# Harmonic feature embedding, product-key lookup with causal attention, Mamba and expert layers

A Trainium2 kernel in raw Bass, and a series of changes to it. Each change is traced through the code, then its result is given.

The tensor, scalar and vector engines run the same `schedule`, so the stages stand in one agreed order on their queues, and semaphores order the engines against each other. A batch has 32 units of tile and head. In each unit the vector engine weights the fetched rows, the tensor engine sums them with identity matmuls, and the scalar engine copies the sums to `k_now` and `val`; `turn_kT` later transposes a pair of heads into `kT`. `weave` places between these the steps of generators for routing, attention, the two scan directions and the experts. Routing fills a ring of eight tiles of row ids and weights, and `hand_over` copies one tile's ids to `ids_now`, from which its rows are fetched.

## The inputs

The reference program's inputs, by name, type and shape:

~~~text
x: int32 [8, 512]
itok_BS_0_23: int32 [8, 512]
itok_BS_0_11: int32 [8, 512]
itok_BS_0_30: int32 [8, 512]
L0_tok_hw: float32 [4, 3]
L0_tok_ph: float32 [4, 3]
L0_tok_W1: float32 [24, 128]
L0_tok_b1: float32 [128]
L0_tok_W2: float32 [128, 64]
L0_tok_b2: float32 [64]
L0_tok_gamma: float32 [64]
L0_tok_beta: float32 [64]
L0_tok_Wres: float32 [24, 64]
L0_tok_bres: float32 [64]
L0_ffn_Wq_pk: float32 [64, 512]
L0_ffn_pk_keys: float32 [2, 64, 8, 32]
L0_ffn_Wq: float32 [64, 512]
L0_ffn_keys_table: float32 [32768, 64]
L0_ffn_values_table: float32 [32768, 64]
L0_ffn_Wo: float32 [512, 64]
L1_attn_W_in: float32 [512, 64]
L1_attn_W_g: float32 [512, 512]
L1_attn_b_g: float32 [512]
L1_attn_W_xp_f: float32 [48, 128]
L1_attn_W_xp_b: float32 [48, 128]
L1_attn_W_dt_f: float32 [128, 16]
L1_attn_b_dt_f: float32 [128]
L1_attn_W_dt_b: float32 [128, 16]
L1_attn_b_dt_b: float32 [128]
L1_attn_A_log_f: float32 [128, 16]
L1_attn_A_log_b: float32 [128, 16]
L1_attn_D_f: float32 [128]
L1_attn_D_b: float32 [128]
L1_attn_W_out: float32 [64, 256]
L1_ffn_Wg: float32 [64, 8]
L1_ffn_bg: float32 [8]
L1_ffn_bias: float32 [8]
L1_ffn_W1: float32 [8, 64, 128]
L1_ffn_b1: float32 [8, 128]
L1_ffn_W2: float32 [8, 128, 64]
L1_ffn_b2: float32 [8, 64]
~~~

## The kernel

This version passes the check below. Parts that the changes do not touch are left out, as marked.

~~~python
from contextlib import ExitStack
import concourse.bass as bass
from concourse import mybir
ALU = mybir.AluOpType
ACT = mybir.ActivationFunctionType
AX = mybir.AxisListType
F32 = mybir.dt.float32
BF16 = mybir.dt.bfloat16
I32 = mybir.dt.int32
U32 = mybir.dt.uint32
P = 128
D = 64
B, S = 8, 512
TILES = B * S // P
TPB = S // P
EPS = 1e-5
HARM, NPER = 3, 4
FD = NPER * 2 * HARM
GROUPS = 4
GTOK = B * S // GROUPS
TWO_PI = 6.283185307179586
ROUND = 12582912.0
PI_A, PI_B, PI_C = 6.28125, 0.0019350051879882812, 3.019916050561733e-07
PI_MAX = 3.1415925
HEADS = 8
NKEY = 64
TOPK = 16
KDIM = 32
ROWS = 2 * HEADS
CAND = [TOPK // (a + 1) for a in range(TOPK)]
NCAND = sum(CAND)
WIDE = sum(1 for n in CAND if n > 1)
LOW = -3.0e38
SLOTS = 4
RING = 8
XRING = 4
FOLD = TOPK // 2
LOOKUP = 2
ROUTE_STEPS = 12
ROUTING_STEPS = 3 + TPB * ROUTE_STEPS
ATTEND_STEPS = HEADS + 5
GATES_STEPS, OUT_STEPS, EXPERTS_STEPS = 8, 2, 12
DI, NST, RANK = 128, 16, 16
DIRECTION_STEPS = NST + 6
CHUNK_STEPS = TILES // 2 + 4
CHUNKS_BETWEEN = (B - 2) // (TPB - 1)
FIRST_TOWER_STEPS = (B - 2) * CHUNK_STEPS + (TPB - 1) * ATTEND_STEPS
TOWER_STEPS = TPB * ATTEND_STEPS + GATES_STEPS + 2 * DIRECTION_STEPS + OUT_STEPS + EXPERTS_STEPS
ATANH = (2.0, 0.6666632294654846, 0.4002459645271301, 0.27965158224105835, 0.28157779574394226)
EXP, EDIM = 8, 128
def program(nc, A, out):
    ctx = ExitStack()
    with ctx:
        def sb(name, shape, dt=F32):
            return ctx.enter_context(nc.sbuf_tensor(name, shape, dt))
        def sem(name):
            return ctx.enter_context(nc.semaphore(name))
        bank = [ctx.enter_context(nc.psum_tensor(f"bank{i}", [P, 512], F32)) for i in range(8)]
        h = sb("h", [P, TILES, D])
        xT = sb("xT", [D, XRING * S])
        idf = sb("idf", [P, P])
        idb = sb("idb", [P, P], BF16)
        causal = sb("causal", [P, P], BF16)
        cand_no = sb("cand_no", [P, NCAND])
        head_base = sb("head_base", [P, HEADS, TOPK])
        exp_no = sb("exp_no", [P, EXP])
        ones = sb("ones", [1, P])
        spread3 = sb("spread3", [P, 2 * NST], BF16)
        w_feat = sb("w_feat", [P, 5 + 128 + D])
        tW1, tWres = w_feat[:, 5:5 + 128], w_feat[:, 5 + 128:]
        tW2 = sb("tW2", [128, D])
        tb1 = sb("tb1", [P, 1])
        trow = sb("trow", [P, 4, D])
        wqpk = sb("wqpk", [D, ROWS * KDIM])
        keys = sb("keys", [P, 4, 4 * NKEY])
        wq = sb("wq", [D, HEADS * D])
        wo = sb("wo", [P, 4, D])
        winT = sb("winT", [D, 4 * DI])
        wgT = sb("wgT", [P, 4, 4 * DI])
        bg_m = sb("bg_m", [P, 4])
        wxpT = sb("wxpT", [P, 2, P])
        wdtT = sb("wdtT", [RANK, 2, DI])
        bdt = sb("bdt", [P, 2])
        negA = sb("negA", [P, 2, NST])
        Dskip = sb("Dskip", [P, 2])
        woutT = sb("woutT", [P, 2, D])
        eWg = sb("eWg", [D, EXP])
        ebias = sb("ebias", [P, 2, EXP])
        eW1 = sb("eW1", [D, EXP, EDIM])
        eb1 = sb("eb1", [P, EXP])
# ... lines 91 to 141 left out
        def norm_set(tag):
            return dict(
                xc=sb(f"xc_{tag}", [P, TPB, D]), sq=sb(f"sq_{tag}", [P, TPB, D]),
                s=sb(f"s_{tag}", [P, TPB]), v=sb(f"v_{tag}", [P, TPB]), y0=sb(f"y0_{tag}", [P, TPB]),
                t=sb(f"t_{tag}", [P, TPB]), r=sb(f"r_{tag}", [P, TPB]), l=sb(f"l_{tag}", [P, TPB]))
        NR, NM = norm_set("r"), norm_set("m")
# ... lines 148 to 163 left out
        NE = []
# ... lines 165 to 175 left out
        loaded = sem("loaded")
        ids_in, w_feat_in = sem("ids_in"), sem("w_feat_in")
        consts = sem("consts")
        weights_zeroed = sem("weights_zeroed")
        angle_done, feat_done, scaled_feat = sem("angle_done"), sem("feat_done"), sem("scaled_feat")
        h1_ps, h1_sb, h2_ps, h2_read = sem("h1_ps"), sem("h1_sb"), sem("h2_ps"), sem("h2_read")
        t_var, t_rstd = sem("t_var"), sem("t_rstd")
        u_var, u_rstd, u_sq, u_rl2 = sem("u_var"), sem("u_rstd"), sem("u_sq"), sem("u_rl2")
        f_done, fT_ps, fT_sb = sem("f_done"), sem("fT_ps"), sem("fT_sb")
        mixed = sem("mixed")
        score_ps, score_exp, mix_sb = sem("score_ps"), sem("score_exp"), sem("mix_sb")
        mixT_ps, mixT_read, m_sq, m_rl2 = sem("mixT_ps"), sem("mixT_read"), sem("m_sq"), sem("m_rl2")
        r_var, r_rstd, r_x, r_xT_ps, r_xT = (sem("r_" + x) for x in ("var", "rstd", "x", "xT_ps", "xT"))
        q_ps, q_sb, sim_ps, sim_sb = sem("q_ps"), sem("q_sb"), sem("sim_ps"), sem("sim_sb")
        picked, shifted, exped, ids_ready = sem("picked"), sem("shifted"), sem("exped"), sem("ids_ready")
        landed = [sem(f"landed{i}") for i in range(SLOTS)]
        weighted, summed, kv_sb, kT_ps, kT_sb = (sem(x) for x in ("weighted", "summed", "kv_sb", "kT_ps", "kT_sb"))
        aq_ps, aq_sb = sem("aq_ps"), sem("aq_sb")
        a_s, a_max, a_exp, a_T, a_Tsb, a_o, a_norm = (sem("a_" + x) for x in ("s", "max", "exp", "T", "Tsb", "o", "norm"))
        ao_T, ao_sb, ao_ps, ao_h = sem("ao_T"), sem("ao_sb"), sem("ao_ps"), sem("ao_h")
        m_var, m_rstd, m_x, m_xT_ps, m_xT = (sem("m_" + x) for x in ("var", "rstd", "x", "xT_ps", "xT"))
        xz_ps, xz_sb, mean_in, gsh_ps, gsh_in, sig_e, act_in = (
            sem(x) for x in ("xz_ps", "xz_sb", "mean_in", "gsh_ps", "gsh_in", "sig_e", "act_in"))
        xd_ps, xd_sb, dt_ps, sp_e, dt_in = (sem(x) for x in ("xd_ps", "xd_sb", "dt_ps", "sp_e", "dt_in"))
        bc_in = sem("bc_in")
        B_ps, C_ps, dA_in, dBu_in, scanned, hC_in, y_ps = (
            sem(x) for x in ("B_ps", "C_ps", "dA_in", "dBu_in", "scanned", "hC_in", "y_ps"))
        y_in, m_out_ps, m_done = sem("y_in"), sem("m_out_ps"), sem("m_done")
        e_var, e_rstd, e_x, e_xT_ps, e_xT = (sem("e_" + x) for x in ("var", "rstd", "x", "xT_ps", "xT"))
        lg_ps, lg_read, top_d, top_e, hid_ps, hid_sb, y2_ps, y2_read, e_done = (
            sem(x) for x in ("lg_ps", "lg_read", "top_d", "top_e", "hid_ps", "hid_sb", "y2_ps", "y2_read", "e_done"))
        stored = sem("stored")
        block = ctx.enter_context(nc.Block())
        def count(n):
            return max(n, 0) if isinstance(n, int) else n
        def t_is(b, j, t):
            return isinstance(b, int) and b * TPB + j == t
        def folds(b):
            return isinstance(b, int) and b == 0
        def idle(steps):
            for _ in range(steps):
                yield
        def schedule(eng, all_tokens, hand_over, sums, route_norm, route, attend, gates, direction, mix_out, experts):
            weigh, add_up, turn_kT = sums
            def routing(b):
                yield from route_norm(b)
                for j in range(TPB):
                    yield from route(b * TPB + j)
            def tower(b, now=True):
                yield from attend(b - 1, TPB - 1, (ao_h, b * TPB - 1))
                yield from gates(b - 1)
                yield from direction(b - 1, 0, b * TPB)
                if now:
                    yield from attend(b, 0, (y_in, 2 * b - 1))
                yield from direction(b - 1, 1, b * TPB + now)
                yield from mix_out(b - 1)
                if now:
                    yield from attend(b, 1, (m_done, b))
                yield from experts(b - 1)
                if now:
                    yield from attend(b, 2, (y2_read, b * TPB))
            def first_tower():
                q = 2
                for i in range(TPB - 1):
                    for _ in range(CHUNKS_BETWEEN):
                        yield from all_tokens(q, (ao_h, i))
                        q += 1
                    yield from attend(0, i, (mixT_read, q))
            def weave(lines, u, units):
                for line, steps in lines:
                    for _ in range(steps * u // units, steps * (u + 1) // units):
                        next(line)
            def batch(b, *lines):
                units = TPB * HEADS
                for u in range(units):
                    j, hd = divmod(u, HEADS)
                    if u == 0 and not t_is(b, j, 0):
                        turn_kT(b - 1, TPB - 1, 3)
                    elif u > 0 and u % 2 == 0:
                        turn_kT(*((b, j, hd // 2 - 1) if hd > 0 else (b, j - 1, 3)))
                    weigh(b, j, hd)
                    weave(lines, u, units)
                    add_up(b, j, hd)
            def many(*stages):
                for stage in stages:
                    yield from stage
            for _ in all_tokens(0, (consts, 1)):
                pass
            lines = [(all_tokens(1, (consts, 1)), CHUNK_STEPS), (many(route_norm(0), route(0)), 3 + ROUTE_STEPS)]
            for u in range(CHUNK_STEPS):
                weave(lines, u, CHUNK_STEPS)
            hand_over(0, 0)
            batch(0, (first_tower(), FIRST_TOWER_STEPS),
                  (many(*(route(t) for t in range(1, TPB)), routing(1)), (TPB - 1) * ROUTE_STEPS + ROUTING_STEPS))
            with eng.Fori(1, B - 1) as b:
                batch(b, (tower(b), TOWER_STEPS), (routing(b + 1), ROUTING_STEPS))
            batch(B - 1, (tower(B - 1), TOWER_STEPS))
            turn_kT(B - 1, TPB - 1, 3)
            for _ in tower(B, now=False):
                pass
        settled = {}
        def settle(eng):
            if eng not in settled:
                settled[eng] = sem(f"settled{len(settled)}")
            eng.sem_inc(settled[eng], 1)
        def bc(ap, shape, axis):
            return ap.unsqueeze(axis).broadcast_to(shape)
        n_loads = []
        @block.sync
        def _(sp):
            def load(dst, src):
                sp.dma_start(dst, src).then_inc(loaded, 16)
                n_loads.append(1)
            sp.sem_inc(stored, 16)
            sp.dma_start(idsb, A["ids_by_feature"]).then_inc(ids_in, 16)
            sp.dma_start(w_feat[:], A["feature_weights"]).then_inc(w_feat_in, 16)
            load(tW2[:], A["L0_tok_W2"])
            load(tb1[:], A["L0_tok_b1"].unsqueeze(1))
            for i, name in enumerate(("L0_tok_b2", "L0_tok_gamma", "L0_tok_beta", "L0_tok_bres")):
                load(trow[:, i, :], bc(A[name], [P, D], 0))
            load(wqpk[:], A["L0_ffn_Wq_pk"])
            load(wq[:], A["L0_ffn_Wq"])
            load(wo[:], A["L0_ffn_Wo"].rearrange("(c p) n -> p c n", p=P))
            load(winT[:], A["W_inT"])
            load(wgT[:], A["W_gT"].rearrange("(c p) n -> p c n", p=P))
            load(bg_m[:], A["b_gT"])
            sp.wait_ge(weights_zeroed, 1)
            for d, s in enumerate("fb"):
                load(wxpT[:, d, 0:RANK], A["W_xpT_" + s][:, 0:RANK])
                for i in range(1, 4):
                    load(wxpT[:, d, 2 * NST * i:2 * NST * (i + 1)], A["W_xpT_" + s][:, RANK:RANK + 2 * NST])
                load(wdtT[:, d, :], A["W_dtT_" + s])
                load(bdt[:, d:d + 1], A["L1_attn_b_dt_" + s].unsqueeze(1))
                load(negA[:, d, :], A["L1_attn_A_log_" + s])
                load(Dskip[:, d:d + 1], A["L1_attn_D_" + s].unsqueeze(1))
            load(woutT[:], A["W_outT"].rearrange("(c p) n -> p c n", p=P))
            load(eWg[:], A["L1_ffn_Wg"])
            load(ebias[:, 0, :], bc(A["L1_ffn_bg"], [P, EXP], 0))
            load(ebias[:, 1, :], bc(A["L1_ffn_bias"], [P, EXP], 0))
            load(eW1[:], A["L1_ffn_W1"].rearrange("e d f -> d e f"))
            load(eb1[:], A["eb1T"])
            load(eW2[:], A["L1_ffn_W2"].rearrange("e f d -> f e d"))
            load(eb2[:], A["L1_ffn_b2"].rearrange("e d -> (e d)").unsqueeze(0))
# ... lines 319 to 327 left out
        LOADS = len(n_loads)
        @block.gpsimd
        def _(pool):
# ... lines 331 to 344 left out
            pool.iota(cand_no[:], pattern=[[1, NCAND]], base=0, channel_multiplier=0,
                      allow_small_or_imprecise_dtypes=True)
            pool.iota(exp_no[:], pattern=[[1, EXP]], base=0, channel_multiplier=0,
                      allow_small_or_imprecise_dtypes=True)
            pool.iota(head_base[:], pattern=[[NKEY * NKEY, HEADS], [0, TOPK]], base=0, channel_multiplier=0,
                      allow_small_or_imprecise_dtypes=True).then_inc(consts, 1)
            with pool.Fori(0, TILES // 2) as t2:
                for u in range(2):
# ... lines 353 to 364 left out
        def _(pe):
            mm = pe.matmul
            pe.wait_ge(consts, 1)
            def hidden(n):
                c, g = divmod(n, GROUPS)
                r = slice(32 * g, 32 * g + FD)
                pe.wait_ge(h1_sb, max(n - 1, 0))
                mm(bank[n % 2][:, :], tW1[r, :], feat[r, c * S:c * S + S], start=True, stop=True).then_inc(h1_ps, 1)
            pe.wait_ge(scaled_feat, 1)
            hidden(0)
            pe.wait_ge(loaded, 16 * LOADS)
            for n in range(2 * GROUPS):
# ... lines 377 to 382 left out
                for j in range(TPB):
                    ps = bank[2 + n % 2]
                    mm(ps[:, D * j:D * j + D], h1[:, n % 2, P * j:P * j + P], tW2[:], start=True, stop=True)
                    last = mm(ps[:, 256 + D * j:256 + D * j + D], feat[r, c * S + P * j:c * S + P * j + P], tWres[r, :],
                              start=True, stop=True)
                last.then_inc(h2_ps, 1)
            for q in range(B):
# ... lines 390 to 393 left out
                last.then_inc(fT_ps, 1)
            def all_tokens(q, free):
                n = q * TILES
                def scores(j):
                    pe.wait_ge(score_exp, max(n + j - 1, 0))
                    mm(bank[4 + j % 2][:, :], fT[:, P * j:P * j + P], fT[:, q * S:q * S + S],
                       start=True, stop=True).then_inc(score_ps, 1)
                pe.wait_ge(free[0], free[1])
                pe.wait_ge(fT_sb, B)
                scores(0)
                yield
                for j in range(TILES):
                    if j + 1 < TILES:
                        scores(j + 1)
                    pe.wait_ge(score_exp, n + j + 1)
                    mm(bank[7][0:D + 1, :], f1[:, j, :], esc[:, j % 2, :], start=(j == 0),
                       stop=(j == TILES - 1)).then_inc(mixed, 1)
                    if j % 2 == 1:
                        yield
                yield
                pe.wait_ge(mix_sb, q + 1)
                pe.wait_ge(mixT_read, q)
                for j in range(TPB):
                    last = pe.transpose(bank[6][:, (D + 1) * j:(D + 1) * (j + 1)], uT[:, P * j:P * j + P],
                                        idf[0:D + 1, 0:D + 1])
                last.then_inc(mixT_ps, 1)
                yield
                yield
            def turn_kT(b, j, c):
                p = (b * TPB + j) * 4 + c
                pe.wait_ge(kv_sb, 2 * p + 2)
                pe.transpose(bank[3][:, 0:P], k_now[:, P * c:P * c + P], idf[:]).then_inc(kT_ps, 1)
            def weigh(b, j, hd):
                pass
            def add_up(b, j, hd):
                m = (b * TPB + j) * HEADS + hd
                pe.wait_ge(weighted, m + 1)
                pe.wait_ge(kv_sb, count(m - 1))
                if hd % 2 == 1:
                    pe.wait_ge(kT_sb, count((b * TPB + j) * 4 + hd // 2))
                n = FOLD if folds(b) else TOPK
                for k in range(n):
                    last = mm(bank[3 * (hd % 2)][:, 0:2 * D], idf[:], rows[:, hd % SLOTS, k, :],
                              start=(k == 0), stop=(k == n - 1))
                last.then_inc(summed, 1)
            def route_norm(b):
                yield from idle(2)
                pe.wait_ge(r_x, b + 1)
                pe.wait_ge(sim_sb, b * TPB)
                settle(pe)
                for j in range(TPB):
                    last = pe.transpose(bank[1][0:D, P * j:P * j + P], NR["sq"][:, j, :], idf[:])
                last.then_inc(r_xT_ps, 1)
                yield
            def route(t):
                pe.wait_ge(r_xT, t // TPB + 1)
                pe.wait_ge(sim_sb, t)
                settle(pe)
                for c in range(4):
                    last = mm(bank[1][:, P * c:P * c + P], wqpk[:, P * c:P * c + P],
                              xT[:, bass.ds((t % (XRING * TPB)) * P, P)], start=True, stop=True)
                last.then_inc(q_ps, 1)
                yield
                pe.wait_ge(q_sb, t + 1)
                for c in range(4):
                    last = mm(bank[1 + c // 2][:, 256 * (c % 2):256 * (c % 2) + 256], qpkT[:, c, :], keys[:, c, :],
                              start=True, stop=True)
                last.then_inc(sim_ps, 1)
                yield from idle(ROUTE_STEPS - 1)
            def attend(b, i, free):
                par = b % 2
                t = b * TPB + i
                g = t * HEADS
                def scores(u):
                    pe.wait_ge(a_exp, count(g + u - 1))
                    ps = bank[4 + u % 2]
                    mm(ps[:, 0:P * (i + 1)], qz[:, u, :], kT[:, par, u // 2, 0:P * (i + 1)], start=True, stop=False)
                    mm(ps[:, P * i:P * i + P], idb[:], causal[:], start=False, stop=True).then_inc(a_s, 1)
                def turn_probs(u):
                    pe.wait_ge(a_exp, g + u + 1)
                    pe.wait_ge(a_Tsb, g + u)
                    for j in range(i + 1):
                        last = pe.transpose(bank[6][:, P * j:P * j + P], prob[:, u % 2, P * j:P * j + P], idf[:])
                    last.then_inc(a_T, 1)
                def mix_values(u):
                    pe.wait_ge(a_Tsb, g + u + 1)
                    pe.wait_ge(a_norm, g + u)
                    for j in range(i + 1):
                        last = mm(bank[7][:, 0:D], probT[:, u % 2, j, :], val[:, par, j, u, :],
                                  start=(j == 0), stop=(j == i))
                    last.then_inc(a_o, 1)
                pe.wait_ge(free[0], free[1])
                pe.wait_ge(kT_sb, 4 * t + 4)
                settle(pe)
                for c in range(4):
                    last = mm(bank[6][:, P * c:P * c + P], wq[:, P * c:P * c + P],
                              xT[:, bass.ds((t % (XRING * TPB)) * P, P)], start=True, stop=True)
                last.then_inc(aq_ps, 1)
                yield
                pe.wait_ge(aq_sb, t + 1)
                scores(0)
                yield
                for u in range(HEADS):
                    if u + 1 < HEADS:
                        scores(u + 1)
                    turn_probs(u)
                    if u > 0:
                        mix_values(u - 1)
                    yield
                mix_values(HEADS - 1)
                yield
                pe.wait_ge(a_norm, g + HEADS)
                for c in range(4):
                    last = pe.transpose(bank[6][:, P * c:P * c + P], o_now[:, P * c:P * c + P], idf[:])
                last.then_inc(ao_T, 1)
                yield
                pe.wait_ge(ao_sb, t + 1)
                for c in range(4):
                    last = mm(bank[7][:, 0:D], oT[:, c, :], wo[:, c, :], start=(c == 0), stop=(c == 3))
                last.then_inc(ao_ps, 1)
                yield
            def gates(b):
                yield from idle(2)
                pe.wait_ge(m_x, b + 1)
                settle(pe)
                for j in range(TPB):
                    last = pe.transpose(bank[4][0:D, P * j:P * j + P], NM["sq"][:, j, :], idf[:])
                last.then_inc(m_xT_ps, 1)
                yield
                pe.wait_ge(m_xT, b + 1)
                for c in range(4):
                    mm(bank[4 + (c + 1) % 4][:, :], winT[:, P * c:P * c + P], xt4, start=True,
                       stop=True).then_inc(xz_ps, 1)
                yield
                pe.wait_ge(mean_in, b + 1)
                for m in range(4):
                    for k in range(4):
                        last = mm(bank[5][:, m:m + 1], wgT[:, k, P * m:P * m + P], xmean[:, k:k + 1],
                                  start=(k == 0), stop=(k == 3))
                last.then_inc(gsh_ps, 1)
                yield from idle(GATES_STEPS - 4)
            def direction(b, d, tiles):
                m = b * 2 + d
                n0 = m * NST
                def spread_B(n):
                    if n >= 2:
                        pe.wait_ge(dBu_in, n0 + n - 1)
                    mm(bank[4 + 2 * (n % 2)][:, :], spread3[:, n:n + 1].broadcast_to([P, P]), bc3[:],
                       start=True, stop=True).then_inc(B_ps, 1)
                def spread_C(n):
                    if n >= 1:
                        pe.wait_ge(hC_in, n0 + n)
                    mm(bank[5][:, :], spread3[:, NST + n:NST + n + 1].broadcast_to([P, P]), bc3[:],
                       start=True, stop=True).then_inc(C_ps, 1)
                def add_y(n):
                    pe.wait_ge(hC_in, n0 + n + 1)
                    mm(bank[7][:, :], idf[:], hC[:, n % 2, :], start=(n == 0), stop=(n == NST - 1)).then_inc(y_ps, 1)
                pe.wait_ge(act_in, b + 1)
                mm(bank[6][:, :], wxpT[:, d, :], xz[:, 2 * d, :], start=True, stop=True).then_inc(xd_ps, 1)
                yield
                pe.wait_ge(ao_h, tiles)
                if d == 1:
                    pe.wait_ge(y_in, m)
                pe.wait_ge(xd_sb, m + 1)
                mm(bank[7][:, :], wdtT[:, d, :], dt_low, start=True, stop=True).then_inc(dt_ps, 1)
                yield
                yield
# ... lines 561 to 572 left out
                yield from idle(2)
            def mix_out(b):
                pe.wait_ge(y_in, 2 * b + 2)
                for j in range(TPB):
                    for d in range(2):
                        last = mm(bank[6][:, D * j:D * j + D], gate[:, 2 * d, P * j:P * j + P], woutT[:, d, :],
                                  start=(d == 0), stop=(d == 1))
                last.then_inc(m_out_ps, 1)
                yield from idle(OUT_STEPS)
            def experts(b):
                yield from idle(2)
                pe.wait_ge(e_x, b + 1)
# ... lines 585 to 590 left out
                for j in range(TPB):
                    last = mm(bank[5][:, EXP * j:EXP * j + EXP], xt4[:, P * j:P * j + P], eWg[:], start=True, stop=True)
                last.then_inc(lg_ps, 1)
                for e in range(EXP):
                    if e >= 2:
                        pe.wait_ge(hid_sb, EXP * b + e - 1)
                    mm(bank[6 + e % 2][:, :], eW1[:, e, :], xt4, start=True, stop=True).then_inc(hid_ps, 1)
                    if e % 2 == 1:
                        yield
                pe.wait_ge(lg_read, b + 1)
                pe.wait_ge(hid_sb, EXP * b + EXP)
                for j in range(TPB):
                    ps = bank[4 + j % 2]
                    if j >= 2:
                        pe.wait_ge(y2_read, TPB * b + j - 1)
                    mm(ps[:, :], ones[:], eb2[:], start=True, stop=False)
                    for e in range(EXP):
                        last = mm(ps[:, D * e:D * e + D], hid[:, e, P * j:P * j + P], eW2[:, e, :],
                                  start=False, stop=(e == EXP - 1))
                    last.then_inc(y2_ps, 1)
                    yield
                yield
            schedule(pe, all_tokens, lambda t, parity: None, (weigh, add_up, turn_kT), route_norm, route, attend, gates, direction, mix_out, experts)
        @block.scalar
        def _(act):
            ac = act.activation
            act.wait_ge(consts, 1)
            def rstd(N, done_v, done_r, n, scale=1.0):
                act.wait_ge(done_v, n + 1)
# ... lines 620 to 644 left out
            for q in range(B):
                act.wait_ge(fT_ps, q + 1)
                ac(fT[:, q * S:q * S + S], bank[q % 2][0:D, :], ACT.Copy).then_inc(fT_sb, 1)
            def all_tokens(q, free):
                n = q * TILES
                def expo(j):
                    act.wait_ge(score_ps, n + j + 1)
                    act.wait_ge(mixed, max(n + j - 1, 0))
                    ac(esc[:, j % 2, :], bank[4 + j % 2][:, :], ACT.Exp).then_inc(score_exp, 1)
                expo(0)
                yield
                for j in range(TILES):
                    if j + 1 < TILES:
                        expo(j + 1)
                    if j % 2 == 1:
                        yield
                act.wait_ge(mixed, n + TILES)
                act.wait_ge(mixT_ps, q)
                ac(uT, bank[7][0:D + 1, :], ACT.Copy).then_inc(mix_sb, 1)
                yield
                rstd(NM, m_sq, m_rl2, q, scale=2.0 ** 40)
                yield
                yield
            def turn_kT(b, j, c):
                p = (b * TPB + j) * 4 + c
                act.wait_ge(kT_ps, p + 1)
                ac(kT[:, b % 2, c, P * j:P * j + P], bank[3][:, 0:P], ACT.Copy).then_inc(kT_sb, 1)
            def weigh(b, j, hd):
                pass
            def add_up(b, j, hd):
                m = (b * TPB + j) * HEADS + hd
                ps = bank[3 * (hd % 2)]
                act.wait_ge(summed, SLOTS + m + 1)
                ac(k_now[:, D * hd:D * hd + D], ps[:, 0:D], ACT.Copy)
                ac(val[:, b % 2, j, hd, :], ps[:, D:2 * D], ACT.Copy).then_inc(kv_sb, 1)
            def route_norm(b):
                rstd(NR, r_var, r_rstd, b)
                yield from idle(2)
                act.wait_ge(r_xT_ps, b + 1)
                ac(xT[:, bass.ds((b % XRING) * S, S)], bank[1][0:D, :], ACT.Copy).then_inc(r_xT, 1)
                yield
            def route(t):
                act.wait_ge(q_ps, t + 1)
                ac(qpkT[:, :, :].rearrange("p c t -> p (c t)"), bank[1][:, :], ACT.Copy).then_inc(q_sb, 1)
                yield
                act.wait_ge(sim_ps, t + 1)
                act.wait_ge(picked, t)
                for i in range(2):
                    last = ac(sim[:, 8 * i:8 * i + 8, :].rearrange("p r k -> p (r k)"), bank[1 + i][:, :], ACT.Copy)
                last.then_inc(sim_sb, 1)
                yield from idle(5)
                act.wait_ge(shifted, t + 1)
                ac(shift[:], shift[:], ACT.Exp).then_inc(exped, 1)
                yield from idle(6)
            def attend(b, i, free):
                t = b * TPB + i
                g = t * HEADS
# ... lines 702 to 727 left out
                yield
            def gates(b):
                rstd(NM, m_var, m_rstd, b)
                yield from idle(2)
                act.wait_ge(m_xT_ps, b + 1)
                ac(xt4, bank[4][0:D, :], ACT.Copy).then_inc(m_xT, 1)
                yield
                for c in range(4):
                    act.wait_ge(xz_ps, 4 * b + c + 1)
                    ac(xz[:, c, :], bank[4 + (c + 1) % 4][:, :], ACT.Copy, accum_out=xsum[:, c:c + 1]).then_inc(xz_sb, 1)
                yield from idle(2)
                act.wait_ge(gsh_in, b + 1)
                for c in range(4):
                    last = ac(gate[:, c, :], xz[:, c, :], ACT.Exp, bias=ngsh[:, c:c + 1], scale=-1.0)
                last.then_inc(sig_e, 1)
                yield from idle(3)
            def direction(b, d, tiles):
                m = b * 2 + d
                n0 = m * NST
                def decay(n):
                    if n >= 2:
                        act.wait_ge(scanned, n0 + n - 1)
                    ac(dA[:, n % 2, :], dt[:], ACT.Exp, scale=negA[:, d, n:n + 1]).then_inc(dA_in, 1)
                act.wait_ge(xd_ps, m + 1)
                ac(bc3[:], bank[6][:, :], ACT.Copy)
                ac(dt_low, bank[6][0:RANK, :], ACT.Copy).then_inc(xd_sb, 1)
                yield
                act.wait_ge(dt_ps, m + 1)
                ac(sp_relu, bank[7][:, :], ACT.Relu, bias=bdt[:, d:d + 1])
                ac(sp_w, bank[7][:, :], ACT.Abs, bias=bdt[:, d:d + 1])
                act.drain()
                ac(sp_u, sp_w, ACT.Exp, scale=-1.0).then_inc(sp_e, 1)
                yield from idle(2)
                act.wait_ge(dt_in, m + 1)
                decay(0)
                yield
                for n in range(NST):
                    if n + 1 < NST:
                        decay(n + 1)
                    yield
                yield from idle(2)
            def mix_out(b):
                yield from idle(OUT_STEPS)
            def experts(b):
                rstd(NM, e_var, e_rstd, b)
                yield from idle(2)
                act.wait_ge(e_xT_ps, b + 1)
                ac(xt4, bank[4][0:D, :], ACT.Copy).then_inc(e_xT, 1)
                yield
                act.wait_ge(m_done, b + 1)
                for e in range(EXP):
                    act.wait_ge(hid_ps, EXP * b + e + 1)
                    ac(hid[:, e, :], bank[6 + e % 2][:, :], ACT.Relu, bias=eb1[:, e:e + 1]).then_inc(hid_sb, 1)
                    if e == 3:
                        act.wait_ge(top_d, b + 1)
                        ac(tw[:, 1, :], tw[:, 0, :], ACT.Exp).then_inc(top_e, 1)
                    if e % 2 == 1:
                        yield
                yield from idle(5)
            schedule(act, all_tokens, lambda t, parity: None, (weigh, add_up, turn_kT), route_norm, route, attend, gates, direction, mix_out, experts)
        @block.vector
        def _(dve):
            tt, ts, stt = dve.tensor_tensor, dve.tensor_scalar, dve.scalar_tensor_tensor
            def seq(*ops):
                for i, op in enumerate(ops):
                    last = op()
                    if i + 1 < len(ops):
                        dve.drain()
                return last
            def newton(N, v):
                return (lambda: tt(N["t"][:], N["y0"][:], N["y0"][:], ALU.mult),
                        lambda: tt(N["t"][:], N["t"][:], v, ALU.mult),
                        lambda: ts(N["t"][:], N["t"][:], -0.5, 1.5, ALU.mult, ALU.add),
# ... lines 801 to 809 left out
            def scaled(N, done_r, n):
                dve.wait_ge(done_r, n + 1)
                shape = [P, N["s"].shape[1], D]
                return seq(*newton(N, N["v"][:]),
                           lambda: tt(N["sq"][:], N["xc"][:], bc(N["r"][:], shape, 2), ALU.mult))
            dve.memset(fsum[:], 0.0).then_inc(summed, SLOTS)
            dve.wait_ge(consts, 1)
            dve.wait_ge(ids_in, 16)
            dve.wait_ge(w_feat_in, 16)
# ... lines 819 to 842 left out
            def unit_vectors(i):
                N = NE[i]
# ... lines 845 to 877 left out
            for _ in second:
                pass
            dve.memset(f1[:, :, D:D + 1], 1.0)
            for i in range(2):
# ... lines 882 to 887 left out
            dve.drain()
            def all_tokens(q, free):
                tile4 = slice(q * TPB, q * TPB + TPB)
                yield from idle(CHUNK_STEPS - 2)
                dve.wait_ge(mixT_ps, q + 1)
                mixT = bank[6][:, 0:TPB * (D + 1)].rearrange("p (j d) -> p j d", d=D + 1)
                seq(lambda: dve.reciprocal(tw[:, 0, :].unsqueeze(2), mixT[:, :, D:D + 1]),
                    lambda: ts(tw[:, 0, :], tw[:, 0, :], 1.0 - 0.8, None, ALU.mult),
                    lambda: tt(NM["xc"][:], mixT[:, :, 0:D], bc(tw[:, 0, :], [P, TPB, D], 2),
                               ALU.mult).then_inc(mixT_read, 1),
                    lambda: stt(out=NM["xc"][:], in0=f1[:, tile4, 0:D], scalar=0.8, in1=NM["xc"][:],
                                op0=ALU.mult, op1=ALU.add),
                    lambda: tt(NM["sq"][:], NM["xc"][:], NM["xc"][:], ALU.mult),
                    lambda: dve.tensor_reduce(NM["s"][:], NM["sq"][:], AX.X, ALU.add),
                    lambda: ts(NM["v"][:], NM["s"][:], 1e-24, None, ALU.max).then_inc(m_sq, 1))
                yield
                dve.wait_ge(m_rl2, q + 1)
                seq(lambda: ts(NM["y0"][:], NM["y0"][:], 2.0 ** 20, None, ALU.mult),
                    *newton(NM, NM["v"][:]),
                    lambda: tt(NM["xc"][:], NM["xc"][:], bc(NM["r"][:], [P, TPB, D], 2), ALU.mult),
                    lambda: tt(h[:, tile4, :], h[:, tile4, :], NM["xc"][:], ALU.add))
                dve.drain()
                yield
            def turn_kT(b, j, c):
                pass
            def add_up(b, j, hd):
                pass
            def hand_over(t, parity):
                dve.tensor_copy(ids_now[:, parity, :], ids_ring[:, t % RING, :]).then_inc(ids_ready, 1)
            def weigh(b, j, hd):
                t = b * TPB + j
                slot = hd % SLOTS
                if hd == (5 if t_is(b, j, 0) else 3) and not t_is(b, j, TILES - 1):
                    hand_over(t + 1, (j + 1) % 2)
                dve.wait_ge(landed[slot], 16 * TOPK * (t * (HEADS // SLOTS) + hd // SLOTS + 1))
                last = tt(rows[:, slot, :, :], rows[:, slot, :, :],
                          bc(w_ring[:, t % RING, TOPK * hd:TOPK * hd + TOPK], [P, TOPK, 2 * D], 2), ALU.mult)
                if folds(b):
                    dve.drain()
                    last = tt(rows[:, slot, 0:FOLD, :], rows[:, slot, 0:FOLD, :], rows[:, slot, FOLD:TOPK, :], ALU.add)
                last.then_inc(weighted, 1)
            def route_norm(b):
                dve.wait_ge(r_xT_ps, b)
                centre(NR, h[:, bass.ds(b * TPB, TPB), :], r_var)
                yield
                scaled(NR, r_rstd, b).then_inc(r_x, 1)
                yield
                yield
            def route(t):
                ring = t % RING
                yield from idle(2)
# ... lines 939 to 1013 left out
                yield
            def attend(b, i, free):
                t = b * TPB + i
                g = t * HEADS
                def row_max(u):
                    dve.wait_ge(a_s, g + u + 1)
                    dve.tensor_reduce(negmax[:, u % 2:u % 2 + 1], bank[4 + u % 2][:, 0:P * (i + 1)], AX.X, ALU.max,
                                      negate=True).then_inc(a_max, 1)
                def normalise(u):
                    dve.wait_ge(a_o, g + u + 1)
# ... lines 1024 to 1041 left out
                hi = h[:, t, :]
                tt(hi, hi, bank[7][:, 0:D], ALU.add).then_inc(ao_h, 1)
                dve.drain()
                yield
            def gates(b):
                tile4 = bass.ds(b * TPB, TPB)
                centre(NM, h[:, tile4, :], m_var)
                yield
                scaled(NM, m_rstd, b).then_inc(m_x, 1)
                yield from idle(3)
                dve.wait_ge(xz_sb, 4 * b + 4)
                ts(xmean[:], xsum[:], 1.0 / S, None, ALU.mult).then_inc(mean_in, 1)
                yield
                dve.wait_ge(gsh_ps, b + 1)
                seq(lambda: tt(gsh[:], bank[5][:, 0:4], bg_m[:], ALU.add),
                    lambda: ts(ngsh[:], gsh[:], -1.0, None, ALU.mult).then_inc(gsh_in, 1))
                yield
                dve.wait_ge(sig_e, b + 1)
                g2 = gate[:, :, :].rearrange("p c s -> p (c s)")
                seq(lambda: ts(g2, g2, 1.0, None, ALU.add),
                    lambda: dve.reciprocal(g2, g2))
                dve.drain()
                yield
                for c in (0, 2, 1, 3):
                    last = stt(out=xz[:, c, :], in0=xz[:, c, :], scalar=gsh[:, c:c + 1], in1=gate[:, c, :],
                               op0=ALU.add, op1=ALU.mult)
                last.then_inc(act_in, 1)
                dve.drain()
                yield
            def direction(b, d, tiles):
                m = b * 2 + d
                n0 = m * NST
# ... lines 1074 to 1112 left out
                seq(lambda: stt(out=xa, in0=xa, scalar=Dskip[:, d:d + 1], in1=bank[7][:, :], op0=ALU.mult,
                                op1=ALU.add),
                    lambda: tt(gate[:, 2 * d, :], xa, zs, ALU.mult).then_inc(y_in, 1))
                dve.drain()
                yield
            def mix_out(b):
                tile4 = bass.ds(b * TPB, TPB)
                yield
                dve.wait_ge(m_out_ps, b + 1)
                tt(h[:, tile4, :], h[:, tile4, :], bank[6][:, 0:TPB * D].rearrange("p (j d) -> p j d", d=D),
                   ALU.add).then_inc(m_done, 1)
                dve.drain()
                yield
            def experts(b):
                tile4 = bass.ds(b * TPB, TPB)
                centre(NM, h[:, tile4, :], e_var)
# ... lines 1129 to 1164 left out
                for j in range(TPB):
                    dve.wait_ge(y2_ps, TPB * b + j + 1)
                    mixv = gate[:, j, :].rearrange("p (e d) -> p e d", d=D)
                    tt(mixv, bank[4 + j % 2][:, :].rearrange("p (e d) -> p e d", d=D),
                       bc(comb[:, 0, j, :], [P, EXP, D], 2), ALU.mult).then_inc(y2_read, 1)
                    dve.drain()
                    dve.tensor_reduce(ymix[:, j, :], gate[:, j, :].rearrange("p (e d) -> p d e", d=D), AX.X, ALU.add)
# ... lines 1172 to 1177 left out
                yield
            schedule(dve, all_tokens, hand_over, (weigh, add_up, turn_kT), route_norm, route, attend, gates, direction, mix_out, experts)
def kernel(**inputs):
    import numpy as np
# ... lines 1182 to 1211 left out
    arrays = {k: np.ascontiguousarray(v) for k, v in arrays.items()}
    nc = bacc.Bacc("TRN2", target_bir_lowering=False, num_devices=1)
    A = {k: nc.dram_tensor("in_" + k, v.shape, mybir.dt.from_np(v.dtype), kind="ExternalInput").ap()
         for k, v in arrays.items()}
    out = nc.dram_tensor("out", (B, S, D), F32, kind="ExternalOutput").ap()
    program(nc, A, out)
    r = run_bass_kernel_spmd(nc, [{"in_" + k: v for k, v in arrays.items()}], core_ids=[0])
    return r.results[0]["out"]
~~~

## The check

Each version is built for the chip and then run in the instruction-level simulator with its race detector on. The run must end, and the outputs must be finite and agree with the reference within bounds. A version can fail by a data race (a PSUM bank conflict among them), a semaphore race, a deadlock, NaN or inf, wrong values, a read of memory that it has not written, or a refusal by the build. The simulator fills memory that was never written with NaN and refuses most reads of bytes that still belong to an earlier tile.

## Change 1, to the kernel above

~~~diff
--- before.py
+++ after.py
@@ -43,6 +43,7 @@
 DI, NST, RANK = 128, 16, 16
 DIRECTION_STEPS = NST + 6
 CHUNK_STEPS = TILES // 2 + 4
+CHUNK_AFTER = 6
 CHUNKS_BETWEEN = (B - 2) // (TPB - 1)
 FIRST_TOWER_STEPS = (B - 2) * CHUNK_STEPS + (TPB - 1) * ATTEND_STEPS
 TOWER_STEPS = TPB * ATTEND_STEPS + GATES_STEPS + 2 * DIRECTION_STEPS + OUT_STEPS + EXPERTS_STEPS
@@ -221,19 +222,22 @@
                 yield from route_norm(b)
                 for j in range(TPB):
                     yield from route(b * TPB + j)
-            def tower(b, now=True):
+            def mamba_experts(b):
+                yield from gates(b)
+                for d in range(2):
+                    yield from direction(b, d, (b + 1) * TPB)
+                yield from mix_out(b)
+                yield from experts(b)
+            def tower(b):
                 yield from attend(b - 1, TPB - 1, (ao_h, b * TPB - 1))
                 yield from gates(b - 1)
                 yield from direction(b - 1, 0, b * TPB)
-                if now:
-                    yield from attend(b, 0, (y_in, 2 * b - 1))
-                yield from direction(b - 1, 1, b * TPB + now)
+                yield from attend(b, 0, (y_in, 2 * b - 1))
+                yield from direction(b - 1, 1, b * TPB + 1)
                 yield from mix_out(b - 1)
-                if now:
-                    yield from attend(b, 1, (m_done, b))
+                yield from attend(b, 1, (m_done, b))
                 yield from experts(b - 1)
-                if now:
-                    yield from attend(b, 2, (y2_read, b * TPB))
+                yield from attend(b, 2, (y2_read, b * TPB))
             def first_tower():
                 q = 2
                 for i in range(TPB - 1):
@@ -241,37 +245,45 @@
                         yield from all_tokens(q, (ao_h, i))
                         q += 1
                     yield from attend(0, i, (mixT_read, q))
-            def weave(lines, u, units):
+            def evenly(steps, units=TPB * HEADS):
+                return [steps * (u + 1) // units - steps * u // units for u in range(units)]
+            def weave(lines, u):
                 for line, steps in lines:
-                    for _ in range(steps * u // units, steps * (u + 1) // units):
+                    for _ in range(steps[u]):
                         next(line)
             def batch(b, *lines):
-                units = TPB * HEADS
-                for u in range(units):
+                for u in range(TPB * HEADS):
                     j, hd = divmod(u, HEADS)
                     if u == 0 and not t_is(b, j, 0):
                         turn_kT(b - 1, TPB - 1, 3)
                     elif u > 0 and u % 2 == 0:
                         turn_kT(*((b, j, hd // 2 - 1) if hd > 0 else (b, j - 1, 3)))
                     weigh(b, j, hd)
-                    weave(lines, u, units)
+                    weave(lines, u)
                     add_up(b, j, hd)
             def many(*stages):
                 for stage in stages:
                     yield from stage
             for _ in all_tokens(0, (consts, 1)):
                 pass
-            lines = [(all_tokens(1, (consts, 1)), CHUNK_STEPS), (many(route_norm(0), route(0)), 3 + ROUTE_STEPS)]
-            for u in range(CHUNK_STEPS):
-                weave(lines, u, CHUNK_STEPS)
+            beside = all_tokens(1, (consts, 1))
+            lines = [(beside, evenly(CHUNK_STEPS - CHUNK_AFTER, ROUTE_STEPS + 3)),
+                     (many(route_norm(0), route(0)), evenly(ROUTE_STEPS + 3, ROUTE_STEPS + 3))]
+            for u in range(ROUTE_STEPS + 3):
+                weave(lines, u)
             hand_over(0, 0)
-            batch(0, (first_tower(), FIRST_TOWER_STEPS),
-                  (many(*(route(t) for t in range(1, TPB)), routing(1)), (TPB - 1) * ROUTE_STEPS + ROUTING_STEPS))
+            for _ in beside:
+                pass
+            batch(0, (first_tower(), evenly(FIRST_TOWER_STEPS)),
+                  (many(*(route(t) for t in range(1, TPB)), routing(1)), evenly((TPB - 1) * ROUTE_STEPS + ROUTING_STEPS)))
             with eng.Fori(1, B - 1) as b:
-                batch(b, (tower(b), TOWER_STEPS), (routing(b + 1), ROUTING_STEPS))
-            batch(B - 1, (tower(B - 1), TOWER_STEPS))
+                batch(b, (tower(b), evenly(TOWER_STEPS)), (routing(b + 1), evenly(ROUTING_STEPS)))
+            behind = TOWER_STEPS - ATTEND_STEPS
+            last = attend(B - 1, TPB - 1, (ao_h, B * TPB - 1))
+            batch(B - 1, (tower(B - 1), evenly(behind, (TPB - 1) * HEADS) + [5, 5, ATTEND_STEPS - 10] + [0] * 5),
+                  (last, [0] * (TPB - 1) * HEADS + [0, 0, 0, 3, 2, 0, 2, 0]))
             turn_kT(B - 1, TPB - 1, 3)
-            for _ in tower(B, now=False):
+            for _ in many(last, mamba_experts(B - 1)):
                 pass
         settled = {}
         def settle(eng):
@@ -466,6 +478,8 @@
                 g = t * HEADS
                 def scores(u):
                     pe.wait_ge(a_exp, count(g + u - 1))
+                    if u % 2 == 0:
+                        pe.wait_ge(kT_sb, 4 * t + u // 2 + 1)
                     ps = bank[4 + u % 2]
                     mm(ps[:, 0:P * (i + 1)], qz[:, u, :], kT[:, par, u // 2, 0:P * (i + 1)], start=True, stop=False)
                     mm(ps[:, P * i:P * i + P], idb[:], causal[:], start=False, stop=True).then_inc(a_s, 1)
~~~

The change starts the last attention inside the final batch, re-spaces the first steps, and adds a `kT_sb` wait per head pair in `scores`, keeping the one at the head of `attend`. Two things are to be checked: whether every `turn_kT` that a `kT_sb` wait counts is issued before it on the tensor engine, and whether `route(0)` has written `ids_ring` before `hand_over(0, 0)` copies it.

`last` is `attend(7, 3, …)`, so t = 31, and its list gives it three steps at unit 27, two at 28 and two at 30. Its first step keeps `pe.wait_ge(kT_sb, 4 * t + 4)`, which is 128. Each `turn_kT` raises `kT_sb` once: block 0 of tile 31 makes 125 and is called at unit 26, block 1 makes 126 at unit 28, block 2 makes 127 at unit 30, and block 3 makes 128 after the batch.

At unit 27 the tensor engine has therefore issued transposes for 125 and stops for 128. The scalar engine's next copy into `kT` needs `act.wait_ge(kT_ps, p + 1)` with p = 125, that is 126. Only the transpose of unit 28 raises `kT_ps` to 126, and it stands behind the stopped wait in the tensor engine's own program. `kT_sb` stays at 125 and the circle is closed.

Before `hand_over(0, 0)` the loop runs 15 units of one step: three of `route_norm(0)` and all twelve of `route(0)`. That place holds, but the run cannot end.

Verdict: it deadlocks.

Result: the version deadlocked.

~~~text
DeadlockException: Deadlock detected!
simulate(): machine quiescent with 16 timeline(s) still parked — deadlock:
  Core 0: PE waits for ACT, ACT waits for PE.
  The program has branches, so an instruction said to be still to come may never run.
  Core 0: PE is stuck at I-6582 (EventSemaphore, just before kernel.py:503): kT_sb (Sem150) is 125 and must be >= 128. ACT I-9783 (Activation, kernel.py:685) would add 1, but comes 8 instructions after I-9770, where ACT is stuck; 2 more instructions would add to it.
  Core 0: ACT is stuck at 
~~~

## Change 2, to the kernel above

~~~diff
--- before.py
+++ after.py
@@ -483,7 +483,6 @@
                                   start=(j == 0), stop=(j == i))
                     last.then_inc(a_o, 1)
                 pe.wait_ge(free[0], free[1])
-                pe.wait_ge(kT_sb, 4 * t + 4)
                 settle(pe)
                 for c in range(4):
                     last = mm(bank[6][:, P * c:P * c + P], wq[:, P * c:P * c + P],
~~~

The change removes the tensor engine's wait on `kT_sb` at the head of `attend`. Two things are to be checked: whether the remaining waits, such as that on `aq_sb`, order every read of `kT` in `scores` after the copy that writes it, and whether `bank[6]` is free and `xT` written when the `wq` matmuls begin.

`scores(u)` reads block u // 2 of `kT`, for tiles up to its own. Every `attend` of tile t starts after `add_up` of that tile's head 7; the earliest, tile 0, starts at unit 8. That `add_up` makes the tensor engine itself run `pe.wait_ge(kT_sb, count((b * TPB + j) * 4 + hd // 2))`, which is 4t + 3. This covers all earlier tiles and blocks 0 to 2, so `scores(0)` to `scores(5)`. Block 3 is first read by `scores(6)`, which waits for `a_exp` at g + 5, five exponentials of this tile. The Trainium skill's ScalarE page gives exp to that engine alone, its queue is strict FIFO by the PSUM page, and `turn_kT` for block 3 is called there before `attend` begins. Every read is ordered.

`kT_sb` counts copies out of `bank[3]`, not `bank[6]`. The kept `free` wait guards that bank: `mixT_read`, `y_in`, `m_done`, `y2_read` behind all of `hid_sb`, or `ao_h` behind `ao_sb`. For `xT`, the earlier `route(t)` already waited on `r_xT` at t // TPB + 1. Both places hold.

Verdict: it passes the check.

Result: the version passed the check.

## Change 3, on top of change 2

~~~diff
--- before.py
+++ after.py
@@ -43,6 +43,7 @@
 DI, NST, RANK = 128, 16, 16
 DIRECTION_STEPS = NST + 6
 CHUNK_STEPS = TILES // 2 + 4
+CHUNK_AFTER = 6
 CHUNKS_BETWEEN = (B - 2) // (TPB - 1)
 FIRST_TOWER_STEPS = (B - 2) * CHUNK_STEPS + (TPB - 1) * ATTEND_STEPS
 TOWER_STEPS = TPB * ATTEND_STEPS + GATES_STEPS + 2 * DIRECTION_STEPS + OUT_STEPS + EXPERTS_STEPS
@@ -221,19 +222,22 @@
                 yield from route_norm(b)
                 for j in range(TPB):
                     yield from route(b * TPB + j)
-            def tower(b, now=True):
+            def mamba_experts(b):
+                yield from gates(b)
+                for d in range(2):
+                    yield from direction(b, d, (b + 1) * TPB)
+                yield from mix_out(b)
+                yield from experts(b)
+            def tower(b):
                 yield from attend(b - 1, TPB - 1, (ao_h, b * TPB - 1))
                 yield from gates(b - 1)
                 yield from direction(b - 1, 0, b * TPB)
-                if now:
-                    yield from attend(b, 0, (y_in, 2 * b - 1))
-                yield from direction(b - 1, 1, b * TPB + now)
+                yield from attend(b, 0, (y_in, 2 * b - 1))
+                yield from direction(b - 1, 1, b * TPB + 1)
                 yield from mix_out(b - 1)
-                if now:
-                    yield from attend(b, 1, (m_done, b))
+                yield from attend(b, 1, (m_done, b))
                 yield from experts(b - 1)
-                if now:
-                    yield from attend(b, 2, (y2_read, b * TPB))
+                yield from attend(b, 2, (y2_read, b * TPB))
             def first_tower():
                 q = 2
                 for i in range(TPB - 1):
@@ -241,37 +245,45 @@
                         yield from all_tokens(q, (ao_h, i))
                         q += 1
                     yield from attend(0, i, (mixT_read, q))
-            def weave(lines, u, units):
+            def evenly(steps, units=TPB * HEADS):
+                return [steps * (u + 1) // units - steps * u // units for u in range(units)]
+            def weave(lines, u):
                 for line, steps in lines:
-                    for _ in range(steps * u // units, steps * (u + 1) // units):
+                    for _ in range(steps[u]):
                         next(line)
             def batch(b, *lines):
-                units = TPB * HEADS
-                for u in range(units):
+                for u in range(TPB * HEADS):
                     j, hd = divmod(u, HEADS)
                     if u == 0 and not t_is(b, j, 0):
                         turn_kT(b - 1, TPB - 1, 3)
                     elif u > 0 and u % 2 == 0:
                         turn_kT(*((b, j, hd // 2 - 1) if hd > 0 else (b, j - 1, 3)))
                     weigh(b, j, hd)
-                    weave(lines, u, units)
+                    weave(lines, u)
                     add_up(b, j, hd)
             def many(*stages):
                 for stage in stages:
                     yield from stage
             for _ in all_tokens(0, (consts, 1)):
                 pass
-            lines = [(all_tokens(1, (consts, 1)), CHUNK_STEPS), (many(route_norm(0), route(0)), 3 + ROUTE_STEPS)]
-            for u in range(CHUNK_STEPS):
-                weave(lines, u, CHUNK_STEPS)
+            beside = all_tokens(1, (consts, 1))
+            lines = [(beside, evenly(CHUNK_STEPS - CHUNK_AFTER, ROUTE_STEPS + 3)),
+                     (many(route_norm(0), route(0)), evenly(ROUTE_STEPS + 3, ROUTE_STEPS + 3))]
+            for u in range(ROUTE_STEPS + 3):
+                weave(lines, u)
             hand_over(0, 0)
-            batch(0, (first_tower(), FIRST_TOWER_STEPS),
-                  (many(*(route(t) for t in range(1, TPB)), routing(1)), (TPB - 1) * ROUTE_STEPS + ROUTING_STEPS))
+            for _ in beside:
+                pass
+            batch(0, (first_tower(), evenly(FIRST_TOWER_STEPS)),
+                  (many(*(route(t) for t in range(1, TPB)), routing(1)), evenly((TPB - 1) * ROUTE_STEPS + ROUTING_STEPS)))
             with eng.Fori(1, B - 1) as b:
-                batch(b, (tower(b), TOWER_STEPS), (routing(b + 1), ROUTING_STEPS))
-            batch(B - 1, (tower(B - 1), TOWER_STEPS))
+                batch(b, (tower(b), evenly(TOWER_STEPS)), (routing(b + 1), evenly(ROUTING_STEPS)))
+            behind = TOWER_STEPS - ATTEND_STEPS
+            last = attend(B - 1, TPB - 1, (ao_h, B * TPB - 1))
+            batch(B - 1, (tower(B - 1), evenly(behind, (TPB - 1) * HEADS) + [5, 5, ATTEND_STEPS - 10] + [0] * 5),
+                  (last, [0] * (TPB - 1) * HEADS + [0, 0, 0, 3, 2, 0, 2, 0]))
             turn_kT(B - 1, TPB - 1, 3)
-            for _ in tower(B, now=False):
+            for _ in many(last, mamba_experts(B - 1)):
                 pass
         settled = {}
         def settle(eng):
~~~

The change re-spaces the first steps and starts the last attention inside the final batch, between its `turn_kT` calls, leaving `scores` as it was. Two things are to be checked: whether `scores` in `last` reads each block of `kT` only after the scalar engine has copied it, and whether `last` finds `bank[4]` to `bank[7]` free of the tower's use when its steps begin.

`last` is tile 31, with par = 1. `turn_kT(7, 3, 1)` stands at the head of unit 28: the tensor engine transposes block 1 and raises `kT_ps` to 126, and the scalar engine then copies it into `kT[:, 1, 1, 384:512]`. In the same unit `last` takes steps 4 and 5, `scores(2)` and `scores(3)`, which read `kT[:, 1, 1, 0:512]`.

`scores(2)` waits only for `a_exp` at 248 + 1 = 249. `turn_probs(0)` in step 3, at unit 27, already waited for 249, before the transpose was issued, so this wait cannot follow the copy. The latest `kT_sb` wait of the tensor engine is in `add_up` of head 3, for 125; the one for 126 is in head 5's, at unit 29. No printed wait orders these reads against the write of block 1, and they can take batch 5's keys from the same parity slot.

`attend(7, 2, …)` ends at unit 26, and `last` waits for `ao_h` at 31, tile 30's addition, so `bank[4]` to `bank[7]` are free. The race is on `kT`.

Verdict: it fails with a data race.

Result: the version failed with a data race.

~~~text
RaceCondition: Single-core race (core 0)
WRITE(kT) without proper synchronization with prior op READ(kT) which is PE instruction #8233, but this WRITE is only synchronized with PE instructions through #8222.
Prior Instruction I-6569 :  PE Matmult wait:S[a_exp]>=250 out=[dt.float32@bank5_set:[[512, 128], [1, 512]]] in=[dt.float32@kT_set+2560:[[4096, 128], [1, 512]], dt.float32@qz_set+384:[[1024, 128], [1, 128]]] start_tensor_calc=True stop_tensor_calc=False tile_size=(128, 128) tile_position=(0, 0) 
Current Instruction I-9711 : ACT Activation wait:S[kT_ps]>=126 out=[dt.float32@kT_set+2944:[[4096, 128], [1, 128]]] in=[dt.float32@bank3_set:[[512, 128], [1, 128]], 0, 1, 0] func=ActivationFunctionType.Copy  update:S[kT_sb]++1
~~~
